# A change to a kernel

A Trainium2 kernel in raw Bass. Each change is traced through the code before it is run; then its result is given, and at the end why.

## The inputs

From the reference program:

~~~python
kernel_name = 'mk_xattn_ffn_d1_seqx_r4_293de5'
~~~

The reference program's inputs, by name, type and shape:

~~~text
x: float32 [2, 512, 512]
ctx_2048: float32 [2, 1024, 512]
L0_xattn_Wq: float32 [512, 512]
L0_xattn_bq: float32 [512]
L0_xattn_Wkv: float32 [512, 1024]
L0_xattn_bkv: float32 [1024]
L0_xattn_Wp: float32 [512, 512]
L0_xattn_bp: float32 [512]
L0_ffn_Wg: float32 [8, 512, 512]
L0_ffn_Wu: float32 [8, 512, 512]
L0_ffn_Wd: float32 [8, 512, 512]
L0_ffn_Wr: float32 [512, 8]
L0_ffn_temperature: float32 [1]
~~~

## The kernel

This version passes the check below. Parts that the changes do not touch are left out, as marked.

~~~python
import concourse.bass as bass
from concourse import mybir
from contextlib import ExitStack
import numpy as np
F32, F16, BF16 = mybir.dt.float32, mybir.dt.float16, mybir.dt.bfloat16
I16, I32 = mybir.dt.int16, mybir.dt.int32
ALU = mybir.AluOpType
ACT = mybir.ActivationFunctionType
AX = mybir.AxisListType
# ... lines 10 to 16 stand in the diff
QT, KT = T // P, S // P
SG = S // 512
WS = 64.0
PS = 2.0 ** 14
Q_BANKS = (4, 5, 7, 3)
# ... lines 22 to 28 left out
class Steps:
    def __init__(self, engine, sem, base=0, passed=None):
        self.engine, self.sem, self.base, self.n, self.passed = engine, sem, base, 0, passed
    def mark(self, instruction):
        self.n += 1
        instruction.then_inc(self.sem, 1)
    def link(self, instruction):
        self.mark(instruction)
        self.engine.wait_ge(self.sem, self.base + self.n)
        if self.passed:
            self.passed()
def before(k, n):
    return max(k - n, 0) if isinstance(k, int) else k - n
def xattn_moe(nc, A_x, A_ctx, A_wq, A_bq, A_wkv, A_bkv, A_wp, A_bp, A_wg, A_wu, A_wd, A_wr, A_temp, out):
# ... lines 43 to 49 left out
    with ctx:
        def sb(name, shape, dt=F32):
            return ctx.enter_context(nc.sbuf_tensor(name, shape, dt))
        def sem(name):
            return ctx.enter_context(nc.semaphore(name))
# ... lines 55 to 57 left out
        spare = sb("spare", [P, 12288])
        work = sb("work", [P, 13824])
        resid = sb("resid", [P, QT, D])
        values_region = sb("values_region", [P, KT * D // 2])
        def view(region, at, words, dt, pattern=None, **dims):
            v = region[:, at:at + words]
            if dt != F32:
                v = v.bitcast(dt)
            return v.rearrange(pattern, **dims) if pattern else v
# ... lines 67 to 69 left out
        tok_T = view(token_region, 0, DK * T, F16, "p (k t) -> p k t", k=2 * DK)
        wkv_raw = view(token_region, 0, DK * 2 * D, F32, "p (c n) -> p c n", c=DK)
        wkv_hl = view(query_region, 0, DK * 2 * D, F16, "p (l c n) -> p l c n", l=2, c=DK)
        v_T = view(spare, 0, DK * S, F32, "p (m k) -> p m k", m=DK)
        wq_hl = view(spare, 8192, 2048, F16, "p (l c n) -> p l c n", l=2, c=DK)
        wp_raw = view(spare, 10240, 2048, F32, "p (c n) -> p c n", c=DK)
        ctx_T = view(work, 0, 8192, F16, "p (g s k t) -> p g s k t", g=SG, s=DK, k=2 * DK)
        ctx_raw = view(work, 8192, 2048, F32, "p (s d) -> p s d", s=DK)
        wq_raw = view(work, 8192, 2048, F32, "p (c n) -> p c n", c=DK)
        ctx_hl = view(work, 10240, 2048, F16, "p (s l d) -> p s l d", s=DK, l=2)
        bias_raw = view(work, 12288, 1024, F32, "p (n d) -> p n d", n=2)
        bias_hi = view(work, 13312, 512, F16, "p (n d) -> p n d", n=2)
        k_cut = [view(values_region, 512 * n, 512, F16, "p (h r d) -> p h r d", h=H, r=2) for n in range(2)]
# ... lines 83 to 85 left out
        x_hl = view(values_region, 3072, 512, F16, "p (l d) -> p l d", l=2)
        bp_all = view(values_region, 3584, 512, F32)
        q_cut = [view(work, 12288 + 512 * n, 512, F16, "p (h r d) -> p h r d", h=H, r=2) for n in range(2)]
        q_i16 = [view(work, 13312 + 256 * n, 256, I16, "p (h d) -> p h d", h=H) for n in range(2)]
# ... lines 90 to 96 stand in the diff
        att_T = view(work, 9216, 512, F16, "p (k t) -> p k t", k=2 * DK)
        q_now = view(work, 9728, 512, F16, "p (h q) -> p h q", h=H // 2)
        wp_hl = view(work, 10240, 2048, F16, "p (l c n) -> p l c n", l=2, c=DK)
        x1 = view(work, 12288, 512, F32)
        x1_norm = view(work, 12800, 512, F32)
        x1_hl = view(work, 13312, 512, F16, "p (l d) -> p l d", l=2)
        g_gt, g_eq = (view(work, 10240 + 512 * n, 512, F32, "p (t a b) -> p t a b", t=QT, a=E) for n in range(2))
        tok_w = view(work, 11264, QT * E * 5 // 2, BF16, "p (t e c) -> p t e c", t=QT, e=E)
        slot = view(work, 11424, QT * E, F32, "p (t e) -> p t e", t=QT)
        mask = view(work, 11488, QT * E // 2, BF16, "p (t e) -> p t e", t=QT)
        w_raw = [view(spare, 2048 * m, 2048, F32, "p (c n) -> p c n", c=DK) for m in range(3)]
        w_hl = [[view(region, at + 2048 * m, 2048, F16, "p (l c n) -> p l c n", l=2, c=DK) for m in range(3)]
                for region, at in ((spare, 6144), (keys_region, 0))]
        y_out = view(keys_region, 6144, 2048, F32, "p (s d) -> p s d", s=DK)
        hid_T = [view(query_region, 2048 * c, 2048, F16, "p (l f t) -> p l f t", l=2, f=DK) for c in range(2)]
        x_sel_T = [view(work, 2048 * c, 2048, F16, "p (s k t) -> p s k t", s=DK, k=2 * DK) for c in range(2)]
        x_sel = [view(work, 4096 + 2048 * c, 2048, F16, "p (s n) -> p s n", s=DK) for c in range(2)]
# ... lines 114 to 123 left out
        wr_hl = sb("wr_hl", [P, 2, DK, E], F16)
        temp = sb("temp", [P, 1])
        r_temp = sb("r_temp", [P, 1])
# ... lines 127 to 138 left out
        ln255 = sb("ln255", [P, 1])
        s_part = sb("s_part", [P, 2, 3])
        s_max = sb("s_max", [P, 2])
        exp_bias = sb("exp_bias", [P, 2])
# ... lines 143 to 149 stand in the diff
            sb(n, [P, QT, E]) for n in ("g_inh", "g_dist", "g_w", "g_zone", "g_fb", "g_tmp", "g_rank"))
        lower_tri = sb("lower_tri", [P, E, E])
        g_sum, g_none, g_has = (sb(n, [P, QT]) for n in ("g_sum", "g_none", "g_has"))
        g_count = sb("g_count", [P, E])
# ... lines 154 to 156 left out
        slot_row = sb("slot_row", [P, HALF], F16)
# ... lines 158 to 162 left out
        psum = ctx.enter_context(nc.psum_tensor("psum", [P, 8, 512], F32))
        def bank(b):
            return psum[:, b, :]
# ... lines 166 to 168 left out
        dve_step, act_step, pool_step = sem("dve_step"), sem("act_step"), sem("pool_step")
        dve_passed, pe_passed = sem("dve_passed"), sem("pe_passed")
# ... lines 171 to 181 left out
        wq_hi, wq_ready, wp_hi, wp_ready = (
            sem(n) for n in ("wq_hi", "wq_ready", "wp_hi", "wp_ready"))
        q_full = sem("q_full")
        q_out, q_cut_ready, qT_in = ([sem(f"{n}{b}") for b in range(2)] for n in ("q_out", "q_cut_ready", "qT_in"))
        scores_full, max_ready, exp_done = sem("scores_full"), sem("max_ready"), sem("exp_done")
        probs_ready, pv_done = sem("probs_ready"), sem("pv_done")
        probsT_in = [sem(f"probsT_in{b}") for b in range(4)]
# ... lines 189 to 196 stand in the diff
        mask_ready, count_full, n_ready = sem("mask_ready"), sem("count_full"), sem("n_ready")
        w_in = [sem(f"w_in{m}") for m in range(3)]
        w_hi = [sem(f"w_hi{m}") for m in range(3)]
        w_ready = [sem(f"w_ready{m}") for m in range(3)]
# ... lines 201 to 209 left out
        stored, sp_passed = sem("stored"), sem("sp_passed")
        block = ctx.enter_context(nc.Block())
        @block.sync
        def _(sp):
            def passed():
                sp.sem_inc(sp_passed, 1)
            def load_ctx(g):
                sp.dma_start(ctx_raw, ctx_g[bass.ds(g, 1)].rearrange("a p s d -> (a p) s d")).then_inc(ctx_in, 16)
# ... lines 218 to 236 left out
            def transpose_x(j):
                sp.wait_ge(x_cut, j + 1)
                passed()
                sp.dma_start_transpose(tok_T[:, :, bass.ds(j * P, P)], x_hl.rearrange("p l d -> p (l d)")).then_inc(xT_in, 16)
# ... lines 241 to 245 left out
            with nc.allow_non_contiguous_dma("small constants"):
                sp.dma_start(bp_all, A_bp.partition_broadcast(P)).then_inc(small_in, 16)
                sp.dma_start(temp[:, :], A_temp.partition_broadcast(P)).then_inc(small_in, 16)
                sp.dma_start(wr_raw[:, :, :], A_wr.rearrange("(c p) e -> p c e", p=P)).then_inc(small_in, 16)
            for n in range(2):
                half = slice(n * QT // 2, (n + 1) * QT // 2)
                sp.dma_start(resid[:, half, :], x_t[:, half, :]).then_inc(x_in[n], 16)
# ... lines 253 to 286 left out
            def transpose_attention(j):
                sp.wait_ge(att_cut, j + 1)
                passed()
                sp.dma_start_transpose(att_T, att_hl.rearrange("p l d -> p (l d)")).then_inc(attT_in, 16)
            def store_rows(j):
# ... lines 292 to 294 left out
                sp.dma_start_transpose(tok_T[:, :, bass.ds(j * P, P)], rows).then_inc(x1T_in, 16)
                sp.dma_start(x1_rows[bass.ds(j * P, P), :], rows).then_inc(rows_stored, 16)
                sp.dma_start(out_rows[bass.ds(j * P, P), :], x1).then_inc(stored, 16)
            def transpose_tile(i, first, after_rows):
                for h in range(H):
                    u = H * i + h
                    sp.wait_ge(probs_ready, u + 1)
                    passed()
# ... lines 303 to 309 stand in the diff
                    if h == 2 and after_rows:
                        store_rows(i - 2)
                    if h == 3 and not first:
                        transpose_attention(i - 1)
# ... lines 314 to 344 left out
            sp.wait_ge(stored, 16 * QT)
        @block.gpsimd
        def _(pool):
            def passed():
                pool.sem_inc(pool_passed, 1)
# ... lines 350 to 355 left out
            pool.sem_inc(const_ready, 2)
# ... lines 357 to 359 left out
            nc.gpsimd.iota(token[:, 0, :], pattern=[[P, QT]], base=0, channel_multiplier=1).then_inc(tri_ready, 1)
            nc.gpsimd.iota(token[:, 1, :], pattern=[[P, QT]], base=0, channel_multiplier=0).then_inc(tri_ready, 1)
            nc.gpsimd.iota(token[:, 2, :], pattern=[[0, QT]], base=0, channel_multiplier=1).then_inc(tri_ready, 1)
            own.link(nc.gpsimd.memset(scratch[:, :], 1.0))
            own.link(nc.gpsimd.tensor_copy(ones[:, :], scratch[:, :]))
            own.link(nc.gpsimd.affine_select(out=scratch[:, :], in_=scratch[:, :], compare_op=ALU.is_gt, fill=0.0,
                                             base=0, pattern=[[1, P]], channel_multiplier=-1))
            nc.gpsimd.tensor_copy(earlier[:, :], scratch[:, :]).then_inc(tri_ready, 1)
            own.link(nc.gpsimd.memset(lower_tri[:, :, :], 1.0))
            nc.gpsimd.affine_select(out=lower_tri[:, :, :], in_=lower_tri[:, :, :], compare_op=ALU.is_gt, fill=0.0,
                                    base=0, pattern=[[1, E], [-1, E]], channel_multiplier=0).then_inc(tri_ready, 1)
# ... lines 371 to 385 left out
            def x_low(j):
                pool.wait_ge(x_hi, j + 1)
                nc.gpsimd.tensor_tensor(x_hl[:, 1, :], x_norm, x_hl[:, 0, :], ALU.subtract).then_inc(x_cut, 1)
                nc.gpsimd.tensor_tensor(row(j), row(j), bp_all, ALU.add).then_inc(x_biased, 1)
# ... lines 390 to 394 left out
            pool.sem_inc(ln_ready, 1)
# ... lines 396 to 400 left out
            def queries_now(i, second):
                pairs = slice(DK * second, DK * second + DK)
                nc.gpsimd.tensor_copy(q_now[:, pairs, :], q_int[:, pairs, bass.ds(i * P, P)]).then_inc(q_now_ready, 1)
            norm_steps = 15
            def attention_lo(j):
                pool.wait_ge(att_hi, j + 1)
                nc.gpsimd.tensor_tensor(att_hl[:, 1, :], att, att_hl[:, 0, :], ALU.subtract).then_inc(att_cut, 1)
            def normalise(j):
                pool.wait_ge(x1_stats, j + 1)
# ... lines 410 to 413 left out
                nc.gpsimd.tensor_scalar(x1_norm, x1, ln1_mv[:, 0:1], ln1_y[:, :], ALU.subtract, ALU.mult).then_inc(x1_normed, 1)
                assert own.n == norm_steps
                pool.wait_ge(x1_hi, j + 1)
                nc.gpsimd.tensor_tensor(x1_hl[:, 1, :], x1_norm, x1_hl[:, 0, :], ALU.subtract).then_inc(x1_cut, 1)
            def next_queries(i, second):
                pool.wait_ge(scores_full, 3 * H * (i - 1) + 3 * (H // 2) * (1 + second))
# ... lines 420 to 425 left out
            own.base, own.n = own.base + own.n, 0
            pool.wait_ge(wp_hi, DK)
            for c in range(DK):
                own.link(nc.gpsimd.tensor_scalar(wp_raw[:, c, :], wp_raw[:, c, :], v_fold[:, c:c + 1], None, ALU.mult))
                nc.gpsimd.tensor_tensor(wp_hl[:, 1, c, :], wp_raw[:, c, :], wp_hl[:, 0, c, :], ALU.subtract).then_inc(wp_ready, 1)
# ... lines 431 to 433 left out
            norm_base = own.base + own.n
            with pool.Fori(0, QT - 2) as j:
                next_queries(j + 1, 1)
                attention_lo(j)
                next_queries(j + 2, 0)
                normalise(j)
# ... lines 440 to 446 stand in the diff
                pool.wait_ge(selT_in[par], 64 * i)
                passed()
                for t in range(DK):
                    nc.gpsimd.indirect_dma_start(
                        x_sel[par][:, t, :], None, x1_rows, bass.IndirectOffsetOnAxis(ap=slot_tok[par][:, t:t + 1], axis=0)
                    ).then_inc(gathered[par][t], 16)
            def scatter(i, par):
                k = 2 * i + par
                for t in range(DK):
# ... lines 456 to 458 left out
                    nc.gpsimd.indirect_dma_start(
                        out_rows, bass.IndirectOffsetOnAxis(ap=slot_tok[par][:, t:t + 1], axis=0), y_out[:, t, :], None,
                        compute_op=ALU.add).then_inc(y_added[t], 16)
# ... lines 462 to 476 left out
            pool.wait_ge(stored, 16 * QT)
# ... lines 478 to 482 left out
        def _(act):
# ... lines 484 to 487 left out
            def wkv_high(n):
                act.wait_ge(wkv_in[n], 16)
                part = slice(n * D, (n + 1) * D)
                nc.scalar.activation(wkv_hl[:, 0, :, part], wkv_raw[:, :, part], ACT.Copy, scale=WS).then_inc(wkv_hi, 1)
# ... lines 492 to 494 left out
            nc.scalar.activation(bias_hl[0:1, :, :], bias_raw[0:1, :, :], ACT.Copy, scale=WS).then_inc(bias_cut, 1)
            wkv_high(0)
            nc.scalar.activation(bias_hi[32:33, :, :], bias_raw[32:33, :, :], ACT.Copy, scale=WS).then_inc(bias_cut, 1)
            wkv_high(1)
            act.wait_ge(small_in, 64)
            def key_group(g, following):
                for t in range(DK):
# ... lines 502 to 506 left out
                    nc.scalar.activation(v_T[:, t, bass.ds(g * 512, 512)], bank(2 + b), ACT.Identity,
                                         bias=bv_col[:, t:t + 1], scale=1.0 / WS).then_inc(v_out[b], 1)
# ... lines 509 to 518 left out
            nc.scalar.activation(wq_hl[:, 0], wq_raw, ACT.Copy, scale=WS).then_inc(wq_hi, 1)
# ... lines 520 to 522 left out
            with act.Fori(0, QT // 2) as i:
                nc.scalar.activation(v_i16[:, bass.ds(i, 1), :].rearrange("p a k -> p (a k)"),
                                     v_T[:, bass.ds(i, 1), :].rearrange("p a k -> p (a k)"), ACT.Copy,
                                     scale=v_rstep[:, bass.ds(i, 1)]).then_inc(v_rounded, 1)
                nc.scalar.activation(wp_hl[:, 0, bass.ds(i, 1), :].rearrange("p a n -> p (a n)"),
                                     wp_raw[:, bass.ds(i, 1), :].rearrange("p a n -> p (a n)"), ACT.Copy,
                                     scale=v_fold[:, bass.ds(i, 1)]).then_inc(wp_hi, 1)
                for b in range(2):
                    act.wait_ge(q_out[b], i + 1)
                    act.wait_ge(qT_in[b], 16 * i)
                    nc.scalar.activation(q_cut[b], q_i16[b].unsqueeze(2).to_broadcast([P, H, 2, HD]), ACT.Copy
                                         ).then_inc(q_cut_ready[b], 1)
            def cut_weights(k, par, m):
# ... lines 536 to 542 stand in the diff
                act.wait_ge(x1T_in, 16 * j)
                act.wait_ge(rows_stored, 16 * j)
                nc.scalar.activation(x1_hl[:, 0, :], x1_norm, ACT.Copy).then_inc(x1_hi, 1)
            def attention_tile(i, first, after_rows):
                for h in range(H):
                    u = H * i + h
                    act.wait_ge(max_ready, u + 1)
                    nc.scalar.activation(exp_bias[:, h % 2:h % 2 + 1], s_max[:, h % 2:h % 2 + 1], ACT.Identity,
                                         bias=ln255[:, :], scale=q_step_now[:, 1, h:h + 1]).then_inc(act_step, 1)
                    act.wait_ge(act_step, u + 1)
                    if not first or h >= 2:
                        act.wait_ge(probs_ready, u - 1)
                    for part, (b, n, at) in enumerate(((6, 1, 1536), (3 * (h % 2), 3, 0))):
                        nc.scalar.activation(
                            p_int[h % 2][:, at:at + n * 512].rearrange("p (b k) -> p b k", b=n),
                            psum[:, b:b + n, :], ACT.Exp, bias=exp_bias[:, h % 2:h % 2 + 1],
                            scale=q_step_now[:, 0, h:h + 1], accum_out=p_part[:, h, part:part + 1]).then_inc(exp_done, 1)
                    if h == 1 and after_rows:
                        cut_rows(i - 2)
                    if h == 3 and not first:
                        cut_attention(i - 1)
            attention_tile(0, True, False)
# ... lines 565 to 578 stand in the diff
                k = 2 * i + par
                def hidden_hi(f):
                    act.wait_ge(hidden_ready[f % 2], 2 * k + f // 2 + 1)
                    nc.scalar.activation(hid_T[par][:, 0, f, :], hidden[f % 2], ACT.Copy).then_inc(hid_hi, 1)
                for f in range(DK):
                    act.wait_ge(gate_full, DK * k + f + 1)
                    act.wait_ge(hidden_ready[f % 2], 2 * k + f // 2)
                    nc.scalar.activation(tanh_g[f % 2], bank(f % 2), ACT.Tanh, scale=0.5 / WS).then_inc(tanh_ready, 1)
                    if f:
                        hidden_hi(f - 1)
                    if following and f in (1, 2):
                        cut_weights(k + 1, 1 - par, f - 1)
                hidden_hi(DK - 1)
                if following:
                    cut_weights(k + 1, 1 - par, 2)
# ... lines 594 to 614 left out
        def _(dve):
            own = Steps(dve, dve_step)
            def heads(v):
                return v.rearrange("p (h d) -> p h d", h=H)
            def each(v):
                return v.unsqueeze(2).to_broadcast([P, H, HD])
            def ctx_low(g):
                dve.wait_ge(ctx_hi, g + 1)
                nc.vector.tensor_tensor(ctx_hl[:, :, 1, :], ctx_raw, ctx_hl[:, :, 0, :], ALU.subtract).then_inc(ctx_cut, 1)
            def wkv_low(n):
                part = slice(n * D, (n + 1) * D)
                dve.wait_ge(wkv_hi, n + 1)
                nc.vector.scalar_tensor_tensor(wkv_hl[:, 1, :, part], wkv_raw[:, :, part], WS, wkv_hl[:, 0, :, part],
                                               ALU.mult, ALU.subtract).then_inc(wkv_ready, 1)
# ... lines 629 to 631 left out
            nc.vector.scalar_tensor_tensor(bias_hl[32:33, :, :], bias_raw[32:33, :, :], WS, bias_hi[32:33, :, :],
                                           ALU.mult, ALU.subtract).then_inc(bias_ready, 1)
            wkv_low(1)
            key_steps = 3
            def keys(g, t, own):
# ... lines 637 to 641 left out
                nc.vector.tensor_tensor(k_int[b], heads(bank(b)), each(k_rstep[:, :]), ALU.mult).then_inc(k_out[b], 1)
# ... lines 643 to 646 left out
            def normalise_x(j):
# ... lines 648 to 650 left out
                dve.sem_inc(dve_passed, 1)
                nc.vector.tensor_scalar(x_norm, row, ln_mean[:, bass.ds(j, 1)], ln_rstd[:, bass.ds(j, 1)],
                                        ALU.subtract, ALU.mult).then_inc(x_norm_ready, 1)
            def x_statistics(n, own):
# ... lines 655 to 657 left out
                if n == 1:
                    dve.wait_ge(dve_step, own.base + own.n)
                    for t in range(QT):
                        ins = nc.vector.bn_aggr(ln_mv[:, t, :], ln_stats[:, t, :])
                    ins.then_inc(ln_summed, 1)
            def key_group(g, base, following, first=False):
# ... lines 664 to 676 left out
                dve.sem_inc(v_max_done, 1)
                nc.vector.tensor_reduce(v_part[:, :, bass.ds(g, 1)].rearrange("p m a -> p (m a)"),
                                        v_T[:, :, bass.ds(g * 512, 512)], AX.X, ALU.max, apply_absolute_value=True
# ... lines 680 to 685 left out
            nc.vector.scalar_tensor_tensor(wq_hl[:, 1], wq_raw, WS, wq_hl[:, 0], ALU.mult, ALU.subtract).then_inc(wq_ready, 1)
            key_group(SG - 1, head + key_steps * DK * (SG - 1), False)
            own = Steps(dve, dve_step, head + key_steps * DK * SG)
            dve.wait_ge(v_max_done, 2 * SG)
            own.link(nc.vector.tensor_reduce(v_amax[:, :], v_part[:, :, :], AX.X, ALU.max))
            own.link(nc.vector.tensor_scalar(v_step[:, :], v_amax[:, :], 1.0 / 127.0, 1e-8, ALU.mult, ALU.max))
            nc.vector.reciprocal(v_rstep[:, :], v_step[:, :]).then_inc(v_scaled, 1)
            nc.vector.tensor_scalar(v_fold[:, :], v_step[:, :], PS, None, ALU.mult).then_inc(v_scaled, 1)
# ... lines 694 to 700 stand in the diff
            dve.wait_ge(tri_ready, 5)
            def query_pair(i, i2):
                own = Steps(dve, dve_step, head + 2 * query_steps * i)
                for b in range(2):
                    q_bank = bank(Q_BANKS[2 * i2 + b])
                    quantum = q_quantum[:, bass.ds(2 * i + b, 1), :].rearrange("p a h -> p (a h)")
                    dve.wait_ge(q_full, 2 * i + b + 1)
                    own.link(nc.vector.tensor_reduce(q_amax[:, :], heads(q_bank), AX.X, ALU.max, apply_absolute_value=True))
                    own.link(nc.vector.tensor_scalar(quantum, q_amax[:, :], q_scale / WS / 127.0, 1e-8, ALU.mult, ALU.max))
                    dve.sem_inc(dve_passed, 1)
                    own.link(nc.vector.reciprocal(q_rstep[:, :], quantum))
                    dve.wait_ge(q_cut_ready[b], i)
                    nc.vector.scalar_tensor_tensor(q_i16[b], heads(q_bank), q_scale / WS, each(q_rstep[:, :]),
# ... lines 714 to 717 left out
                dve.sem_inc(dve_passed, 1)
                nc.vector.tensor_copy(v_T_int[:, bass.ds(i, 1), :].rearrange("p a k -> p (a k)"),
                                      v_i16[:, bass.ds(i, 1), :].rearrange("p a k -> p (a k)")).then_inc(v_halved, 1)
            with dve.Fori(0, QT // 4) as i:
                query_pair(2 * i, 0)
                query_pair(2 * i + 1, 1)
            own = Steps(dve, dve_step, head + query_steps * QT)
            for n, sign in enumerate((1.0, -1.0)):
                own.mark(nc.vector.tensor_scalar(q_step[:, :, n, :], q_quantum[:, :, :], sign / WS, None, ALU.mult))
# ... lines 727 to 764 stand in the diff
                                               ALU.mult, ALU.subtract).then_inc(w_ready[m], 1)
            def attention_tile(i, base, first):
# ... lines 767 to 805 stand in the diff
            own.link(nc.vector.tensor_scalar(y.bitcast(I32), var.bitcast(I32), -0.5, float(RSQRT_GUESS), ALU.mult, ALU.add))
            for _ in range(3):
                own.link(nc.vector.tensor_tensor(t, y, y, ALU.mult))
                own.link(nc.vector.tensor_tensor(t, t, var, ALU.mult))
                own.link(nc.vector.tensor_scalar(t, t, -0.5, 1.5, ALU.mult, ALU.add))
                own.link(nc.vector.tensor_tensor(y, y, t, ALU.mult))
            nc.vector.tensor_scalar(x1_norm, x1, mean, y, ALU.subtract, ALU.mult).then_inc(x1_normed, 1)
            dve.wait_ge(x1_hi, QT)
            nc.vector.tensor_tensor(x1_hl[:, 1, :], x1_norm, x1_hl[:, 0, :], ALU.subtract).then_inc(x1_cut, 1)
# ... lines 815 to 829 stand in the diff
            dve.wait_ge(dist_exp, 2)
            own.link(nc.vector.tensor_tensor(g_w[:, :, :], g_w[:, :, :], g_zone[:, :, :], ALU.mult))
            own.link(nc.vector.tensor_reduce(g_sum[:, :], g_w[:, :, :], AX.X, ALU.add))
            own.mark(nc.vector.tensor_scalar(g_none[:, :], g_sum[:, :], 1e-8, None, ALU.is_lt))
            own.mark(nc.vector.tensor_scalar(g_has[:, :], g_sum[:, :], 1e-8, None, ALU.is_ge))
            mine = g_fb[:, :, :].unsqueeze(3).to_broadcast([P, QT, E, E])
            others = g_fb[:, :, :].unsqueeze(2).to_broadcast([P, QT, E, E])
            own.mark(nc.vector.tensor_tensor(g_gt, others, mine, ALU.is_gt))
            own.mark(nc.vector.tensor_tensor(g_eq, others, mine, ALU.is_equal))
            dve.wait_ge(dve_step, own.base + own.n)
# ... lines 840 to 842 left out
            own.link(nc.vector.tensor_tensor(g_gt, g_gt, g_eq, ALU.add))
            own.link(nc.vector.tensor_reduce(g_rank[:, :, :], g_gt, AX.X, ALU.add))
            own.link(nc.vector.scalar_tensor_tensor(g_fb[:, :, :], g_rank[:, :, :], 2.0, g_fb[:, :, :], ALU.is_lt, ALU.mult))
            own.link(nc.vector.tensor_reduce(g_sum[:, :], g_fb[:, :, :], AX.X, ALU.add))
# ... lines 847 to 851 left out
            dve.wait_ge(dve_step, own.base + own.n)
# ... lines 853 to 869 left out
            nc.vector.tensor_reduce(n_max[:, :], bank(1)[:, QT * E:QT * E + E], AX.X, ALU.max).then_inc(n_ready, 1)
# ... lines 871 to 876 left out
            def select_tokens(own, e, first_slot):
                own.link(nc.vector.tensor_scalar(slot_now[:, :], slot[:, :, bass.ds(e, 1)].rearrange("p t a -> p (t a)"),
                                                 float(-first_slot), None, ALU.add))
                for t in range(QT):
                    ins = nc.vector.tensor_scalar(select[:, t, :], slot_row[:, :], slot_now[:, t:t + 1], None, ALU.is_equal)
                ins.then_inc(select_ready, 1)
            def slots(own, i, par):
# ... lines 884 to 886 left out
                parts = bank(7)[:, 0:5 * DK].rearrange("p (s c) -> p s c", c=5)
                own.link(nc.vector.tensor_reduce(slot_tok_f[:, :], parts[:, :, 0:2], AX.X, ALU.add))
                own.mark(nc.vector.tensor_copy(slot_tok[par][:, :], slot_tok_f[:, :]))
                nc.vector.tensor_reduce(slot_w[par][:, :], parts[:, :, 2:5], AX.X, ALU.add).then_inc(slots_ready, 1)
            def expert(i, par, base, e, first_slot, following):
                own = Steps(dve, dve_step, base)
                k = 2 * i + par
                after = (i, 1) if par == 0 else (i + 1, 0)
# ... lines 895 to 917 left out
            def experts(k0, first_slot, base):
# ... lines 919 to 925 left out
                base = base + own.n
# ... lines 927 to 934 left out
            base = experts(0, 0, own.base + own.n)
# ... lines 936 to 938 left out
        def _(pe):
            def product(out, lhs, rhs, pieces=range(DK), start=True, stop=True):
                terms = [(c, a, b) for c in pieces for a, b in PASSES]
                for n, (c, a, b) in enumerate(terms):
                    ins = nc.tensor.matmul(out, lhs(a, c), rhs(b, c), start=start and n == 0, stop=stop and n == len(terms) - 1)
                return ins
            def add_bias(out, n):
                return nc.tensor.matmul(out, bias_one[0:33, :], bias_hl[0:33, n, :], start=False, stop=True)
            with pe.Fori(0, SG) as g:
# ... lines 948 to 950 left out
                for t in range(DK):
# ... lines 952 to 957 left out
                    add_bias(bank(b), 0).then_inc(k_full, 1)
                    pe.wait_ge(wkv_ready, 2)
                    pe.wait_ge(v_out[b], 2 * g + t // 2)
                    product(bank(2 + b), lambda a, c: wkv_hl[:, a, c, D + t * P:D + t * P + P], ctx_cols).then_inc(v_full, 1)
            pe.wait_ge(wq_ready, 1)
            with pe.Fori(0, QT // 4) as i:
                for n in range(4):
# ... lines 965 to 970 left out
                    pe.sem_inc(pe_passed, 1)
                    product(bank(Q_BANKS[n]), lambda a, c: tok_T[:, a * DK + c, bass.ds(t * P, P)], lambda b, c: wq_hl[:, b, c, :], stop=False)
                    add_bias(bank(Q_BANKS[n]), 1).then_inc(q_full, 1)
                for b in range(2):
                    pe.wait_ge(q_out[b], 2 * i + 1)
# ... lines 976 to 1004 stand in the diff
                rows = slice(64 * (h % 2), 64 * (h % 2) + 64)
                if h % (H // 2) == 0:
                    pe.wait_ge(q_now_ready, 2 * i + h // (H // 2) + 1)
                if first and h == 1:
                    for b in range(2):
                        pe.wait_ge(q_out[b], QT // 2)
                if not first or h >= 2:
                    pe.wait_ge(exp_done, 2 * u - 2)
                for piece in range(4):
                    if piece == 3 and (not first or h >= 1):
                        pe.wait_ge(exp_done, 2 * u - 1)
                    ins = nc.tensor.matmul(bank(6 if piece == 3 else 3 * (h % 2) + piece), q_now[rows, h // 2, :],
                                           key_parts[rows, h // 2, piece * 512:piece * 512 + 512], start=True, stop=True)
                    if piece >= 1:
                        ins.then_inc(scores_full, 1)
# ... lines 1020 to 1044 stand in the diff
                    ins = nc.tensor.matmul(bank(1)[:, t * E:t * E + E], (earlier if r == t else ones)[:, :], mask[:, r, :],
                                           start=r == 0, stop=r == min(t, QT - 1))
            ins.then_inc(count_full, 1)
            def list_slots(i, par, e):
# ... lines 1049 to 1051 left out
                for s in range(DK):
                    for t in range(QT):
                        ins = nc.tensor.matmul(bank(7)[:, 5 * s:5 * s + 5], select[:, t, s * P:s * P + P],
                                               tok_w[:, t, bass.ds(e, 1), :].rearrange("p a c -> p (a c)"),
                                               start=t == 0, stop=t == QT - 1)
                ins.then_inc(list_full, 1)
            def expert(i, par, e, following):
# ... lines 1059 to 1075 left out
                for t in range(DK):
                    pe.wait_ge(y_ready[t % 2], 2 * k + t // 2)
                    for last in (False, True):
                        if t == 0:
                            pe.wait_ge(hid_cut, DK * k + DK - 1 + last)
                        ins = product(bank(4 + t % 2), lambda a, d: hid_T[par][:, a, d, t * P:t * P + P],
                                      lambda b, d: down[:, b, d, :], pieces=[DK - 1] if last else range(DK - 1),
                                      start=not last, stop=last)
                    ins.then_inc(down_full, 1)
# ... lines 1085 to 1113 left out
~~~

## The check

Each version is built for the chip and then run in the instruction-level simulator with its race detector on. The run must end, and the outputs must be finite and agree with the reference within bounds. A version can fail by a data race, a semaphore race, a deadlock, NaN or inf, wrong values, a read of memory that it has not written, or a refusal by the build. The simulator fills memory that was never written with NaN and refuses most reads of bytes that still belong to an earlier tile. The race detector takes semaphore waits and drains, with what follows from them, as order. Queue order serves between TensorE's matmuls and transposes, except in the row-tile case below; on another engine it does not order a compute instruction's write after an earlier compute instruction's read, whatever the distance. It also counts as data races, when nothing orders them, two engines on one PSUM bank and 32-partition quadrant, reads included; two matmuls from different row tiles of one tiling mode into one bank and quadrant; and two Pool instructions in which different Q7 cores both read or both write the same 16 partitions, the cores being counted from each operand's start partition. A wait on an engine's compute instruction covers its earlier compute instructions. Most reads of SBUF or PSUM bytes last written under another tensor's name are refused, padding included.

## Change 1, to the kernel above

~~~diff
--- before.py
+++ after.py
@@ -10,7 +10,7 @@
 P = 128
 T, S, D = 1024, 2048, 512
 H, HD = 16, 32
-HQ = 4
+HQ = 8
 E, F = 8, 512
 HALF = T // 2
 DK = D // P
@@ -90,7 +90,7 @@
         v_i16 = view(work, 0, DK * S // 2, I16, "p (m k) -> p m k", m=DK)
         v_T_int = view(work, 4096, DK * S // 2, F16, "p (m k) -> p m k", m=DK)
         p_int = [view(work, 1024 * n, 1024, I16) for n in range(2)]
-        p_half = [view(work, 2048 + 1024 * n, 1024, F16) for n in range(2)]
+        p_half = [view(region, at, 1024, F16) for region, at in ((work, 2048), (work, 3072), (spare, 10240), (spare, 11264))]
         p_T = [view(work, 4096 + 1024 * n, 1024, F16, "p (t q) -> p t q", t=KT) for n in range(4)]
         att = view(work, 8192, 512, F32)
         att_hl = view(work, 8704, 512, F16, "p (l d) -> p l d", l=2)
@@ -143,7 +143,7 @@
         p_part = sb("p_part", [P, H, 2])
         p_sum = sb("p_sum", [P, HQ])
         p_rsum = sb("p_rsum", [P, HQ])
-        ln1_stats = sb("ln1_stats", [P, 6])
+        ln1_stats = sb("ln1_stats", [P, 2, 6])
         ln1_mv = sb("ln1_mv", [P, 2])
         ln1_var, ln1_y, ln1_t = (sb(n, [P, 1]) for n in ("ln1_var", "ln1_y", "ln1_t"))
         g_inh, g_dist, g_w, g_zone, g_fb, g_tmp, g_rank = (
@@ -189,8 +189,7 @@
         att_ready, att_cut, attT_in = (sem(n) for n in ("att_ready", "att_cut", "attT_in"))
         proj_full, proj_out, x1T_in = (sem(n) for n in ("proj_full", "proj_out", "x1T_in"))
         att_hi, x1_normed, x1_hi, x1_cut = sem("att_hi"), sem("x1_normed"), sem("x1_hi"), sem("x1_cut")
-        q_now_ready, x1_stats, pool_passed, x1_summed = (
-            sem(n) for n in ("q_now_ready", "x1_stats", "pool_passed", "x1_summed"))
+        q_now_ready, x1_stats, pool_passed = (sem(n) for n in ("q_now_ready", "x1_stats", "pool_passed"))
         logits_full = sem("logits_full")
         neg_exp, dist_ready, dist_exp = sem("neg_exp"), sem("dist_ready"), sem("dist_exp")
         tri_ready = sem("tri_ready")
@@ -303,7 +302,7 @@
                     if not first or h >= 4:
                         sp.wait_ge(pv_done, u - 3)
                         passed()
-                    sp.dma_start_transpose(p_T[h % 4], p_half[h % 2]).then_inc(probsT_in[h % 4], 16)
+                    sp.dma_start_transpose(p_T[h % 4], p_half[h % 4]).then_inc(probsT_in[h % 4], 16)
                     if first and h in (9, 11, 13):
                         sp.wait_ge(v_rounded, DK)
                         load_weights(0, 0, [(h - 9) // 2])
@@ -440,7 +439,6 @@
             next_queries(QT - 1, 1)
             attention_lo(QT - 2)
             normalise(QT - 2)
-            attention_lo(QT - 1)
             def gather(i, par):
                 k = 2 * i + par
                 pool.wait_ge(slots_ready, k + 1)
@@ -536,7 +534,7 @@
                 act.wait_ge(w_in[m], 16 * k + 16)
                 nc.scalar.activation(w_hl[par][m][:, 0], w_raw[m], ACT.Copy, scale=WS).then_inc(w_hi[m], 1)
             def cut_attention(j):
-                act.wait_ge(att_ready, HQ * j + HQ)
+                act.wait_ge(att_ready, 2 * j + 2)
                 nc.scalar.activation(att_hl[:, 0, :], att, ACT.Copy).then_inc(att_hi, 1)
             def cut_rows(j):
                 act.wait_ge(x1_normed, j + 1)
@@ -565,14 +563,18 @@
             attention_tile(1, False, False)
             with act.Fori(2, QT) as i:
                 attention_tile(i, False, True)
+            cut_weights(0, 0, 0)
+            cut_rows(QT - 2)
+            cut_weights(0, 0, 1)
             cut_attention(QT - 1)
-            cut_rows(QT - 2)
-            for m in range(3):
-                cut_weights(0, 0, m)
+            for b in range(4):
+                act.wait_ge(probsT_in[b], 16 * H // 4 * QT)
+            cut_weights(0, 0, 2)
             cut_rows(QT - 1)
+            act.wait_ge(logits_full, 1)
+            nc.scalar.activation(g_inh[:, :, :], bank(2)[:, 0:QT * E].rearrange("p (t e) -> p t e", t=QT), ACT.Exp,
+                                 scale=r_temp[:, 0:1]).then_inc(neg_exp, 1)
             act.wait_ge(dist_ready, 1)
-            nc.scalar.activation(g_inh[:, :, :], g_tmp[:, :, :], ACT.Exp, scale=-1.0).then_inc(neg_exp, 1)
-            act.wait_ge(dist_ready, 2)
             nc.scalar.activation(g_w[:, :, :], g_dist[:, :, :], ACT.Exp, scale=-1.0 / 0.1).then_inc(dist_exp, 1)
             nc.scalar.activation(g_fb[:, :, :], g_dist[:, :, :], ACT.Exp, scale=-1.0 / 0.3).then_inc(dist_exp, 1)
             def expert(i, par, following):
@@ -694,7 +696,8 @@
             dve.wait_ge(small_in, 64)
             own.link(nc.vector.tensor_scalar(wr_hl[:, 0], wr_raw[:, :, :], WS, None, ALU.mult))
             own.mark(nc.vector.scalar_tensor_tensor(wr_hl[:, 1], wr_raw[:, :, :], WS, wr_hl[:, 0], ALU.mult, ALU.subtract))
-            own.mark(nc.vector.reciprocal(r_temp[:, :], temp[:, :]))
+            own.link(nc.vector.reciprocal(r_temp[:, :], temp[:, :]))
+            own.mark(nc.vector.tensor_scalar(r_temp[:, :], r_temp[:, :], -1.0 / WS, None, ALU.mult))
             q_scale = float(1.0 / np.sqrt(np.float32(HD)))
             query_steps = 3
             head = own.base + own.n
@@ -727,38 +730,31 @@
             dve.wait_ge(dve_step, own.base + own.n)
             base = own.base + own.n
             def convert(i, h):
-                dve.wait_ge(exp_done, 2 * (H * i + h) + 2)
-                if h >= 2:
-                    dve.wait_ge(probsT_in[(h - 2) % 4], 64 * i + 16 * ((h - 2) // 4 + 1))
-                else:
-                    dve.wait_ge(probsT_in[(h - 2) % 4], 64 * i)
-                nc.vector.tensor_copy(p_half[h % 2], p_int[h % 2]).then_inc(probs_ready, 1)
-            def divide(i, n, own):
+                dve.wait_ge(exp_done, 2 * H * i + 2 * h + 2)
+                nc.vector.tensor_copy(p_half[h % 4], p_int[h % 2]).then_inc(probs_ready, 1)
+            def add_sums(n, own):
                 these = slice(HQ * n, HQ * n + HQ)
-                own.link(nc.vector.tensor_tensor(p_sum[:, :], p_part[:, these, 0], p_part[:, these, 1], ALU.add))
-                own.link(nc.vector.reciprocal(p_rsum[:, :], p_sum[:, :]))
+                own.mark(nc.vector.tensor_tensor(p_sum[:, :], p_part[:, these, 0], p_part[:, these, 1], ALU.add))
+            def invert_sums(own):
+                dve.wait_ge(dve_step, own.base + own.n - 1)
+                own.mark(nc.vector.reciprocal(p_rsum[:, :], p_sum[:, :]))
+            def divide(i, n):
                 dve.wait_ge(pv_done, H * i + HQ * n + HQ)
                 if n == 0:
                     dve.wait_ge(att_cut, i)
-                at = (n % 2) * HQ * HD
-                nc.vector.tensor_tensor(heads(att)[:, these, :], bank(7)[:, at:at + HQ * HD].rearrange("p (h d) -> p h d", h=HQ),
+                these = slice(HQ * n, HQ * n + HQ)
+                nc.vector.tensor_tensor(heads(att)[:, these, :], bank(7)[:, 0:HQ * HD].rearrange("p (h d) -> p h d", h=HQ),
                                         p_rsum[:, :].unsqueeze(2).to_broadcast([P, HQ, HD]), ALU.mult).then_inc(att_ready, 1)
-            def after_attention(j, h, own):
-                if h == 3:
-                    divide(j, 3, own)
-                if h in (11, 15):
-                    half = slice(256 * (h == 15), 256 * (h == 15) + 256)
-                    if h == 11:
-                        dve.wait_ge(stored, 16 * j)
-                    dve.wait_ge(proj_full, 2 * j + (h == 15) + 1)
-                    link = nc.vector.scalar_tensor_tensor(x1[:, half], bank(7)[:, 256:512], 1.0 / PS,
-                                                          resid[:, bass.ds(j, 1), half].rearrange("p a d -> p (a d)"), ALU.mult, ALU.add)
-                    link.then_inc(proj_out, 1)
-                if h == 15:
-                    dve.wait_ge(proj_out, 2 * j + 2)
-                    own.link(nc.vector.bn_stats(ln1_stats[:, :], x1))
-                    dve.sem_inc(x1_summed, 1)
-                    nc.vector.bn_aggr(ln1_mv[:, :], ln1_stats[:, :]).then_inc(x1_stats, 1)
+            def add_projection(j, half, source):
+                columns = slice(256 * half, 256 * half + 256)
+                dve.wait_ge(proj_full, 2 * j + half + 1)
+                nc.vector.scalar_tensor_tensor(x1[:, columns], source, 1.0 / PS, resid[:, bass.ds(j, 1), columns].rearrange("p a d -> p (a d)"),
+                                               ALU.mult, ALU.add).then_inc(proj_out, 1)
+            def half_statistics(j, half, own):
+                dve.wait_ge(proj_out, 2 * j + half + 1)
+                own.mark(nc.vector.bn_stats(ln1_stats[:, half, :], x1[:, 256 * half:256 * half + 256]))
+            def mean_and_variance():
+                nc.vector.bn_aggr(ln1_mv[:, :], ln1_stats[:, :, :].rearrange("p n s -> p (n s)")).then_inc(x1_stats, 1)
             def cut_weights(k, par, m):
                 dve.wait_ge(w_hi[m], k + 1)
                 nc.vector.scalar_tensor_tensor(w_hl[par][m][:, 1], w_raw[m], WS, w_hl[par][m][:, 0],
@@ -767,39 +763,69 @@
                 own = Steps(dve, dve_step, base)
                 for h in range(H):
                     u = H * i + h
+                    if h == 4 and first:
+                        dve.wait_ge(wp_ready, DK)
                     if h >= 2:
                         convert(i, h - 2)
                     elif not first:
                         convert(i - 1, H + h - 2)
-                    if not first:
-                        after_attention(i - 1, h, own)
-                    if h in (7, 11, 15):
-                        divide(i, h // 4 - 1, own)
-                    if h in (0, H // 2):
-                        half = slice(h, h + H // 2)
+                    if h == 4 and not first:
+                        divide(i - 1, 1)
+                    if h == 12:
+                        divide(i, 0)
+                    if h in (10, 14) and not first:
+                        if h == 10:
+                            dve.wait_ge(stored, 16 * (i - 1))
+                        add_projection(i - 1, h // 14, bank(7)[:, 256:512])
+                    if h in (11, 15) and not first:
+                        half_statistics(i - 1, h // 15, own)
+                        statistics = own.n
+                    first_bank = 3 * (h % 2)
+                    dve.wait_ge(scores_full, 3 * H * i + 3 * h + 1)
+                    nc.vector.tensor_reduce(s_part[:, h % 2, 0:1], psum[:, first_bank:first_bank + 2, :], AX.XY, ALU.max)
+                    dve.wait_ge(scores_full, 3 * H * i + 3 * h + 2)
+                    nc.vector.tensor_reduce(s_part[:, h % 2, 1:2], bank(first_bank + 2), AX.X, ALU.max)
+                    dve.wait_ge(scores_full, 3 * H * i + 3 * h + 3)
+                    own.mark(nc.vector.tensor_reduce(s_part[:, h % 2, 2:3], bank(6), AX.X, ALU.max))
+                    parts = own.n
+                    if h in (0, 4):
+                        half = slice(2 * h, 2 * h + H // 2)
                         own.mark(nc.vector.tensor_copy(
                             q_step_now[:, :, half], q_step[:, bass.ds(i, 1), :, half].rearrange("p a n h -> p (a n) h")))
-                    first_bank = 3 * (h % 2)
-                    dve.wait_ge(scores_full, 3 * u + 1)
-                    nc.vector.tensor_reduce(s_part[:, h % 2, 0:1], psum[:, first_bank:first_bank + 2, :], AX.XY, ALU.max)
-                    dve.wait_ge(scores_full, 3 * u + 2)
-                    nc.vector.tensor_reduce(s_part[:, h % 2, 1:2], bank(first_bank + 2), AX.X, ALU.max)
-                    dve.wait_ge(scores_full, 3 * u + 3)
-                    own.link(nc.vector.tensor_reduce(s_part[:, h % 2, 2:3], bank(6), AX.X, ALU.max))
+                    if h == 10 or h == 2 and not first:
+                        add_sums(h // 10 ^ 1, own)
+                    if h == 11 or h == 3 and not first:
+                        invert_sums(own)
+                    dve.wait_ge(dve_step, own.base + parts)
                     nc.vector.tensor_reduce(s_max[:, h % 2:h % 2 + 1], s_part[:, h % 2, :], AX.X, ALU.max).then_inc(max_ready, 1)
+                    if h == 15 and not first:
+                        dve.wait_ge(dve_step, own.base + statistics)
+                        dve.sem_inc(dve_passed, 1)
+                        mean_and_variance()
                 return own.n
             base += attention_tile(0, base, True)
-            per_tile = H + 2 + 2 * HQ + 1
+            per_tile = H + 2 + 4 + 2
             with dve.Fori(1, QT) as i:
                 assert attention_tile(i, base + per_tile * (i - 1), False) == per_tile
             base += per_tile * (QT - 1)
             own = Steps(dve, dve_step, base)
             for h in (H - 2, H - 1):
                 convert(QT - 1, h)
-            for h in range(H):
-                after_attention(QT - 1, h, own)
-                if h in (4, 5):
-                    cut_weights(0, 0, h - 4)
+            add_sums(1, own)
+            dve.wait_ge(dve_step, own.base + own.n)
+            own.mark(nc.vector.reciprocal(p_rsum[:, :], p_sum[:, :]))
+            cut_weights(0, 0, 0)
+            dve.wait_ge(dve_step, own.base + own.n)
+            divide(QT - 1, 1)
+            dve.wait_ge(att_hi, QT)
+            nc.vector.tensor_tensor(att_hl[:, 1, :], att, att_hl[:, 0, :], ALU.subtract).then_inc(att_cut, 1)
+            cut_weights(0, 0, 1)
+            dve.wait_ge(stored, 16 * (QT - 1))
+            for half in range(2):
+                add_projection(QT - 1, half, bank(half)[:, 0:256])
+                half_statistics(QT - 1, half, own)
+            dve.wait_ge(dve_step, own.base + own.n)
+            mean_and_variance()
             dve.wait_ge(x1_stats, QT)
             mean, var, y, t = ln1_mv[:, 0:1], ln_a[:, 0:1], ln_rstd[:, 0:1], ln_b[:, 0:1]
             own.link(nc.vector.tensor_scalar(var, ln1_mv[:, 1:2], LN_EPS, None, ALU.add))
@@ -815,15 +841,11 @@
             cut_weights(0, 0, 2)
             def tokens(v):
                 return v.unsqueeze(2).to_broadcast([P, QT, E])
-            dve.wait_ge(logits_full, 1)
-            zs = nc.vector.tensor_scalar(g_tmp[:, :, :], bank(0)[:, 0:QT * E].rearrange("p (t e) -> p t e", t=QT), 1.0 / WS, r_temp[:, 0:1], ALU.mult, ALU.mult)
-            zs.then_inc(dist_ready, 1)
             dve.wait_ge(neg_exp, 1)
             own.link(nc.vector.tensor_scalar(g_inh[:, :, :], g_inh[:, :, :], 1.0, None, ALU.add))
             own.link(nc.vector.reciprocal(g_inh[:, :, :], g_inh[:, :, :]))
             own.link(nc.vector.tensor_scalar(g_tmp[:, :, :], g_inh[:, :, :], GOLDEN_CENTER, None, ALU.subtract))
-            own.link(nc.vector.tensor_scalar(g_dist[:, :, :], g_tmp[:, :, :], -1.0, None, ALU.mult))
-            nc.vector.tensor_tensor(g_dist[:, :, :], g_dist[:, :, :], g_tmp[:, :, :], ALU.max).then_inc(dist_ready, 1)
+            nc.vector.scalar_tensor_tensor(g_dist[:, :, :], g_tmp[:, :, :], -1.0, g_tmp[:, :, :], ALU.mult, ALU.max).then_inc(dist_ready, 1)
             own.link(nc.vector.tensor_scalar(g_zone[:, :, :], g_inh[:, :, :], GOLDEN_UPPER, None, ALU.is_le))
             own.link(nc.vector.scalar_tensor_tensor(g_zone[:, :, :], g_inh[:, :, :], GOLDEN_LOWER, g_zone[:, :, :],
                                                     ALU.is_ge, ALU.mult))
@@ -976,29 +998,32 @@
             for b in range(2):
                 pe.wait_ge(kT_in[b], 16 * KT // 2)
             def values(i, h, after=False):
-                n, at = h // HQ, (h // HQ) % 2 * HQ * HD + h % HQ * HD
+                n = h // HQ
                 if h % HQ == 0:
-                    pe.wait_ge(att_ready, HQ * i + n)
-                if h in (8, 12) and after:
-                    pe.wait_ge(proj_out, 2 * (i - 1) + h // 4 - 1)
+                    pe.wait_ge(att_ready, 2 * i + n)
+                if h in (6, 10) and after:
+                    pe.wait_ge(proj_out, 2 * (i - 1) + (1 if h == 6 else 2))
                 if not after and h == 0:
                     pe.wait_ge(vT_in, 16 * DK)
                 pe.wait_ge(probsT_in[h % 4], 64 * i + 16 * (h // 4 + 1))
+                at = h % HQ * HD
                 for t in range(KT):
                     ins = nc.tensor.matmul(bank(7)[:, at:at + HD], p_T[h % 4][:, t, :],
                                            v_int[:, t, h * HD:h * HD + HD], start=t == 0, stop=t == KT - 1)
                 ins.then_inc(pv_done, 1)
+            def project(out, j, first, columns):
+                if first:
+                    pe.wait_ge(wp_ready, DK)
+                    pe.wait_ge(attT_in, 16 * j + 16)
+                return product(out, lambda a, c: att_T[:, a * DK + c, :], lambda b, c: wp_hl[:, b, c, columns])
             def after_attention(j, h):
-                if 7 <= h <= 14:
-                    n = h - 7
-                    if n == 0:
-                        pe.wait_ge(wp_ready, DK)
-                        pe.wait_ge(attT_in, 16 * j + 16)
-                    if n % 4 == 0:
-                        pe.wait_ge(proj_out, 2 * j + n // 4)
-                    ins = product(bank(7)[:, 256 + n % 4 * 64:320 + n % 4 * 64], lambda a, c: att_T[:, a * DK + c, :],
-                                  lambda b, c: wp_hl[:, b, c, n * 64:n * 64 + 64])
-                    if n % 4 == 3:
+                if h in (8, 9, 12, 13):
+                    half, piece = (h - 8) // 4, h % 4
+                    if piece == 0:
+                        pe.wait_ge(proj_out, 2 * j + half)
+                    ins = project(bank(7)[:, 256 + piece * P:256 + piece * P + P], j, h == 8,
+                                  slice(256 * half + piece * P, 256 * half + piece * P + P))
+                    if piece:
                         ins.then_inc(proj_full, 1)
             def scores(i, h, first):
                 u = H * i + h
@@ -1020,25 +1045,28 @@
             def attention_tile(i, first):
                 for h in range(H):
                     scores(i, h, first)
-                    if h >= 3:
-                        values(i, h - 3, not first)
+                    if h >= 4:
+                        values(i, h - 4, not first)
                     elif not first:
-                        values(i - 1, h - 3 + H)
+                        values(i - 1, h - 4 + H, True)
                     if not first:
                         after_attention(i - 1, h)
             attention_tile(0, True)
             with pe.Fori(1, QT) as i:
                 attention_tile(i, False)
-            for h in range(H - 3, H):
-                values(QT - 1, h)
-            for h in range(H):
-                after_attention(QT - 1, h)
+            def logits(t):
+                return product(bank(2)[:, t * E:t * E + E], lambda a, c: tok_T[:, a * DK + c, t * P:t * P + P],
+                               lambda b, c: wr_hl[:, b, c, :])
+            for h in range(H - 4, H):
+                values(QT - 1, h, True)
+            pe.wait_ge(exp_done, 2 * H * QT)
+            pe.wait_ge(x1T_in, 16 * (QT - 1))
+            for t in range(QT - 1):
+                logits(t)
+            for half in range(2):
+                project(bank(half)[:, 0:256], QT - 1, half == 0, slice(256 * half, 256 * half + 256)).then_inc(proj_full, 1)
             pe.wait_ge(x1T_in, 16 * QT)
-            pe.wait_ge(proj_out, 2 * QT)
-            for t in range(QT):
-                ins = product(bank(0)[:, t * E:t * E + E], lambda a, c: tok_T[:, a * DK + c, t * P:t * P + P],
-                              lambda b, c: wr_hl[:, b, c, :])
-            ins.then_inc(logits_full, 1)
+            logits(QT - 1).then_inc(logits_full, 1)
             pe.wait_ge(mask_ready, 1)
             for t in range(QT + 1):
                 for r in range(min(t + 1, QT)):
~~~

### Trace

1. The diff, hunk by hunk.
 - `HQ` goes 4 to 8.
 - `p_half` goes from two to four buffers: work 2048, work 3072, spare 10240, spare 11264.
 - `ln1_stats` becomes [P, 2, 6]; `x1_summed` is dropped.
 - SP transposes from `p_half[h % 4]`.
 - Pool loses `attention_lo(QT - 1)`.
 - ACT: new `att_ready` counts, reordered tail, new waits on `probsT_in`, and the gate exp read from bank 2.
 - DVE: `r_temp` scaled by -1/WS; `convert` loses its `probsT_in` waits; `divide`, `add_sums`, `invert_sums`, `add_projection` and statistics are rewritten; `per_tile` is new; new tail; gate shortened.
 - PE: values lag by 4 heads, projection goes in pieces of 128 columns, the tail uses banks 0, 1 and 2.

2. Space of the new buffers. spare 10240..12287 is also `wp_raw` and `w_hl[0][2]` (6144 + 4096 = 10240). The first write there is `convert(0, 2)` at h = 4. It follows `dve.wait_ge(wp_ready, DK)`, which comes after Pool's last read of `wp_raw`. At the end ACT waits `probsT_in[b]` for 16 * 4 * 8 = 512 on each b before `cut_weights(0, 0, 2)`. Both ends close.

3. Counts. DVE marks in a non-first tile: 16 maxima, 2 step copies, 2 `add_sums`, 2 `invert_sums`, 2 `half_statistics`, total 24. `per_tile = H + 2 + 4 + 2` = 24. The assert agrees. In `invert_sums`, the wait at `own.n - 1` reaches the `add_sums` mark: at h = 3, the `s_part` mark alone lies between. At h = 11 of a later tile a statistics mark and an `s_part` mark lie between, so n - 1 is past it. This closes.

4. Bank 7 and progress. `values(i, 8)` runs in PE trip 12 and waits `att_ready` 2i + 1. It is raised by `divide(i, 0)` at DVE h = 12, which needs `pv_done` through head 7, issued in PE trip 11. `values(i, 0)` in trip 4 needs `divide(i - 1, 1)` at DVE h = 4, which needs head 15, issued in trip 3. No cycle. Projection pieces run in trips 8 and 9, raise `proj_full`, and `values(i, 6)` in trip 10 waits `proj_out` 2(i - 1) + 1. Trips 12, 13 and `values(i, 10)` in trip 14 match. DVE never reads bank 7 beside a PE write. Accumulation groups are issued one after another, so `start` in one clears no open group.

5. `p_rsum`. Is the read in `divide` ordered after the reciprocal? Tile 0, h = 11: `own.mark(nc.vector.reciprocal(p_rsum...))` is mark k, while the wait that follows is `own.base + parts`, with parts = k - 1, as `s_part` was marked earlier. Then at h = 12, `convert(0, 10)` waits `exp_done` 22. That comes from ACT's head 10, which needs `max_ready` 11, raised before h = 11's maximum. `divide` waits `pv_done` 8 and `att_cut` 0, both from events before that reciprocal. The first later `dve_step` wait is below `divide` in the same trip. So no semaphore carries the write to this read. The Trainium skill's VectorE page says DRAIN does not make same-engine read-after-write safe, though one intervening DVE instruction removed the stale read on silicon. Two intervene here (the maximum and `convert`), so values would survive. Whether the detector reports it at this distance is less sure, but the check counts waits and drains as order and grants queue order to TensorE. The tail does have the wait before its `divide`.

6. `p_half` reuse. `convert(i, h)` waits only `exp_done`. Slot u % 4 was last read by the DMA transpose of u - 4, and the completion of that is seen by PE in `values(u - 4)`, trip u. Does DVE learn of it? `convert(u)` runs in DVE trip u + 2, after trip u + 1 waited `scores_full` of head u + 1. PE issues `scores(u + 1)` after `values(u - 4)`, which waited `probsT_in`. First trip: `convert(0, 4)` at h = 6 follows scores of head 5, issued after `values(0, 0)`. Across tiles, head 15's convert at the next h = 1 follows scores of the next head 0, issued after `values(11)`. The loop closes.

7. The same at the end. After the loop: `for h in (H - 2, H - 1): convert(QT - 1, h)`. For h = 14 (slot 2, prior reader head 10), the last DVE trip waited scores of head 15, issued after `values(10)`. Closed. For h = 15 (slot 3, spare 11264, prior reader head 11), `values(11)` is issued in PE trip 15 after `scores(15)`, and no further scores exist.
 What other waits might carry it? `exp_done` 256 comes from ACT's head 15, which waits `max_ready` 128, `act_step` and `probs_ready` 126. All are DVE or ACT events leading back to `scores(15)`. `proj_full` at h = 14 reaches PE trip 13, hence `values(9)`. `pv_done` was last waited at 8 heads into the tile. `stored` at h = 10 concerns earlier rows. SP's own wait on `pv_done` u - 3 is for its transpose of head 15, which comes after this convert.
 So DVE writes `p_half[3]` with nothing ordering it after the DMA read of head 11. The removed line `dve.wait_ge(probsT_in[(h - 2) % 4], ...)` used to hold that kind of reuse.

8. Remaining places. Tail banks 0, 1, 2 are written after `exp_done` 2 * H * QT = 256, past all readers of the scores. DVE's `att_hl` low half waits `att_hi` QT and raises `att_cut`, replacing Pool's. ACT's gate exp waits `logits_full` and reads bank 2. Scale `r_temp` = -1/(temp * WS) matches the old 1/WS, 1/temp and -1. `dist_ready` is raised once and waited at 1. No hang appears in the printed lines.

9. Weighing. The unprotected write of `p_half[3]` by the final `convert` against head 11's transpose holds on every schedule as a missing order, and the `p_rsum` read in `divide` lacks a wait earlier in the run. Both are data races in SBUF; numbers may well come out right. The forecast is that the race detector rejects the version.

Verdict before the run: it fails with a data race (chance of passing: 12 in 100).

### Result

The version failed with a data race.

~~~text
RaceCondition: Single-core race (core 0)
READ(p_rsum) without proper synchronization with prior op WRITE(p_rsum) which is DVE instruction #223, but this READ is only synchronized with DVE instructions through #222.
Prior Instruction I-3185 : DVE Reciprocal wait:S[dve_step]>=102 out=[dt.float32@p_rsum_set:[[8, 128], [1, 8]]] in=[dt.float32@p_sum_set:[[8, 128], [1, 8]]]  update:S[dve_step]++1
Current Instruction I-3192 : DVE TensorTensor wait:S[att_cut]>=0 out=[dt.float32@work_set+8192:[[13824, 128], [1, 256]]] in=[dt.float32@psum_set+3584:[[4096, 128], [1, 256]], dt.float32@p_rsum_set:[[8, 128], [1, 8], [0, 32]]] op=AluOpType.mult  update:S[att_ready]++1
~~~

## Trying a fix

Step 5 found it: `reciprocal` writing `p_rsum` is DVE #223, and I-3192, `divide` with `att_cut` >= 0, is synchronized only through #222. The repair needs a `dve_step` wait on `invert_sums` before either looped `divide`; step 7's last `p_half[3]` write needs a `probsT_in` wait too.

~~~diff
--- before.py
+++ after.py
@@ -770,4 +770,6 @@
                     elif not first:
                         convert(i - 1, H + h - 2)
+                    if h == 12 or h == 4 and not first:
+                        dve.wait_ge(dve_step, own.base + own.n)
                     if h == 4 and not first:
                         divide(i - 1, 1)
@@ -811,4 +813,5 @@
             own = Steps(dve, dve_step, base)
             for h in (H - 2, H - 1):
+                dve.wait_ge(probsT_in[h % 4], 64 * (QT - 1) + 48)
                 convert(QT - 1, h)
             add_sums(1, own)
~~~

At h = 4 and h = 12 the latest mark is the reciprocal of the trip before, so `own.n` names it and `per_tile` stays 24. In the tail, 64 * (QT - 1) + 48 counts the transposes of heads 10 and 11 in their slots; neither needs the converts still to come, so no cycle arises. The remaining risk is a race in the new tail that the first message hid. Chance of passing: 77 in 100.

The patched version passed the check.

The run confirms that the patched version passes; it was not run on a chip. The `dve_step` wait before the two looped `divide` calls cures the reported gap. The `probsT_in` hunk was not tested alone, so the run does not prove its need. For head 14 that wait adds nothing new, since `scores(15)` already follows `values(10)`; only head 15 needs it. No part of the change is given up.

## Why change 1 failed

The deciding rule comes from the check: on the Vector engine a read after an earlier write needs a semaphore wait or a drain, or what follows from one, that covers the write; queue order serves between TensorE's matmuls and transposes, except between two matmuls from different row tiles of one tiling mode into one bank and quadrant. The old `divide` linked both the sum and the reciprocal just before its multiply, and the old `convert` waited `probsT_in` itself.

On a chip (not run) the Trainium skill's VectorE page says one intervening DVE instruction removed the stale read; here the maximum and the `tensor_copy` intervene, so the values may well come out right there.

The trace in hindsight. Step 5 decided it with "parts = k - 1". One clause of it is wrong, though not its conclusion: `pv_done` 8 need not be raised "before that reciprocal", since `values(0, 7)` is issued after `scores(0, 11)` and is unordered with the reciprocal. Its doubt whether the detector reports "at this distance" is settled: it does, with two instructions between. Step 7's fault, the last `convert` into `p_half[3]` against head 11's transpose, is not in the message; the code supports it, and the patched version closes it with a wait for 64 * 7 + 48 = 496. Step 9 lists both faults and rightly places `p_rsum` earlier in the run. The 24 marks of step 3 recount correctly.

To carry over. When a linked Vector step is split into a mark and a later consumer, check that some wait or drain before the consumer covers that step, directly or through another engine: a wait for its mark or a later one does, a wait for the mark before it does not. When a ring's reuse rests on the following score matmuls, check the last slots, where none follow.
